# A change to a kernel

A Trainium2 kernel in raw Bass. Each change is traced through the code before it is run; then its result is given, and at the end why.

## The kernel

This version passes the check below. Parts that the changes do not touch are left out, as marked.

~~~python
import concourse.bass as bass
from concourse import mybir
from contextlib import ExitStack
def binary_conv_then_gated_ssm_block(
    nc: bass.Bass,
    x_d: bass.AP,
    conv_k_d: bass.AP,
    w1_d: bass.AP,
    w2_d: bass.AP,
    lsa_d: bass.AP,
    A_d: bass.AP,
    d_w_d: bass.AP,
# ... lines 13 to 20 left out
):
# ... lines 22 to 27 left out
    P = 128
    NB, H, W, C = x_d.shape
    HW = H * W
    NJ = C // P
    GS = C // 32
    RS = 16
    NS = H // RS
    SP = RS * W
    NT = SP // P
    TG = NT // 2
    TP = TG * P
    RT = TP // W
    HB = RT // 2 * W
# ... lines 41 to 46 left out
    KS, PAD = 7, 3
    NST = A_d.shape[1]
    NRED = w1_d.shape[2]
# ... lines 50 to 63 stand in the diff
        def sb(name, shape, dt=fp32):
            return ctx.enter_context(nc.sbuf_tensor(name, shape, dt))
        def pb(name, shape, dt=fp32):
            return ctx.enter_context(nc.psum_tensor(name, shape, dt))
        def sem(name):
            return ctx.enter_context(nc.semaphore(name))
        xt = sb("xt", [P, NJ, HW])
        stage = sb("stage", [P, 4 * SP])
        xin = [stage[:, b * SP:(b + 1) * SP].rearrange("p (t c) -> p t c", c=C) for b in range(3)]
        xm = [stage[:, 3 * SP + b * TP:3 * SP + (b + 1) * TP] for b in range(2)]
# ... lines 74 to 79 stand in the diff
        hsum = sb("hsum", [P, SP])
        squares = hsum[:, 0:SP // 2].bitcast(bf16)
        SQ = TP // 4
        srow = [hsum[:, SP // 2 + b * 2 * SQ:SP // 2 + (b + 1) * 2 * SQ].rearrange("p (a n) -> p a n", a=2)
                for b in range(2)]
        scratch = sb("scratch", [P, 4 * TP], fp16)
# ... lines 86 to 90 left out
        ident = sb("ident", [P, P])
# ... lines 92 to 109 left out
        par = sb("par", [P, NB, 2 * NJ])
# ... lines 111 to 115 left out
        psum = pb("psum", [P, 8 * 512])
        bank = [psum[:, b * 1024:(b + 1) * 1024] for b in range(4)]
# ... lines 118 to 125 left out
        out_strips = out_d.rearrange("b h w c -> b (h w) c")
        def strip(t, j, s):
            return t[:, j, s * SP:(s + 1) * SP]
        NU = H2 // RT
# ... lines 130 to 138 left out
        def banks(t, n):
            return t.rearrange("p (b n) -> p b n", n=512)[:, :, 0:n]
        class Steps:
            def __init__(self, eng, done, base):
                self.eng, self.done, self.base, self.n = eng, done, base, 0
            def __call__(self, ins):
                ins.then_inc(self.done, 1)
                self.n += 1
                self.eng.wait_ge(self.done, self.base + self.n)
        holds = sem("holds")
        def hold(eng, done, value):
            eng.wait_ge(done, value)
            eng.sem_inc(holds, 1)
        scol = sb("scol", [P, 6])
        dcol = sb("dcol", [P, 2])
        states = sb("states", [P, GI])
        lsa = sb("lsa", [H, KS * KS * 2])
# ... lines 156 to 161 stand in the diff
        x_in = [sem(f"x_in{b}") for b in range(3)]
        turned = sem("turned")
# ... lines 164 to 174 left out
        stored = [[sem(f"stored{u}_{j}") for j in range(NJ)] for u in range(NU)]
# ... lines 176 to 199 left out
        SIGN_STEPS = 2 * NJ + NJ * NU
# ... lines 201 to 212 left out
        def turns(b, ring, n):
            return (n + ring - 1 - b) // ring
        with nc.Block() as block:
            @block.sync
            def _(sp):
# ... lines 218 to 239 left out
                def max_out(i):
                    sp.wait_ge(rows_made, i + 1)
                    sp.dma_start(feat_d[1, i, :].rearrange("(b p) -> b p", p=P), pmax_rows[:, :]
                                 ).then_inc(feats_out, 16)
                for dst, src in ((kraw, conv_k_d), (w1, w1_d), (w2, w2_d), (gammas, gamma_d), (betas, beta_d)):
# ... lines 245 to 250 stand in the diff
                    for i in range(GI):
                        sp.dma_start(scol[i * NST:(i + 1) * NST, col:col + 1],
                                     src.rearrange("(n o) -> n o", o=1)).then_inc(p2_params, 16)
# ... lines 254 to 260 stand in the diff
                        sp.wait_ge(turned, i * NTILE + NTILE)
                        for p in range(3):
# ... lines 263 to 265 left out
                        sums_out(i - 2, NS - 1)
                    if channels:
# ... lines 268 to 273 stand in the diff
                        for c in range(4):
                            load_g(i - 1, c)
# ... lines 276 to 304 left out
                for b in range(2):
                    sp.wait_ge(sum_out[b], NB * 16 * turns(b, 2, NS) + 1)
            @block.gpsimd
            def _(pool):
                steps = Steps(pool, consts_made, 0)
                steps(nc.gpsimd.memset(ident[:, :], 0.0))
                steps(nc.gpsimd.affine_select(out=ident[:, :], in_=ident[:, :], compare_op=ALU.not_equal, fill=1.0,
                                              base=0, pattern=[[-1, P]], channel_multiplier=1))
                steps(nc.gpsimd.memset(groups[:, :], 1.0))
                view = groups[:, :].rearrange("p (g c) -> p g c", c=GS)
                steps(nc.gpsimd.affine_select(out=view, in_=view, compare_op=ALU.is_ge, fill=0.0,
                                              base=0, pattern=[[-GS, P // GS], [0, GS]], channel_multiplier=1))
                steps(nc.gpsimd.affine_select(out=view, in_=view, compare_op=ALU.is_ge, fill=0.0,
                                              base=GS - 1, pattern=[[GS, P // GS], [0, GS]], channel_multiplier=-1))
# ... lines 319 to 324 stand in the diff
                for b in range(2):
                    act.sem_inc(sum_out[b], 1)
                def evacuate(i, n, reuse):
# ... lines 328 to 333 left out
                    src = turned_ps(n)[:, 0:TP].rearrange("c (t p) -> c p t", t=TG)
# ... lines 335 to 351 left out
                def inverse_deviation(i):
                    act.wait_ge(var_made, i + 1)
                    nc.scalar.activation(st[:, 6, :], st[:, 5, :], ACT.Ln).then_inc(ln_made, 1)
                    act.wait_ge(ln_made, i + 1)
                    nc.scalar.activation(st[:, 7, :], st[:, 6, :], ACT.Exp, scale=-0.5).then_inc(rstd_made, 1)
# ... lines 357 to 451 left out
            def _(dve):
# ... lines 453 to 456 left out
                steps(nc.vector.tensor_scalar(kval[:, :, :], kval[:, :, :], -2.0, None, ALU.add))
                steps(nc.vector.tensor_reduce(border[:, :], kval[:, :, :], AX, ALU.add))
                steps(nc.vector.tensor_scalar(border[:, :], border[:, :], -HALF, None, ALU.mult))
# ... lines 460 to 465 stand in the diff
                def mean_of_x(i):
                    steps = Steps(dve, mean_steps, i * 2)
# ... lines 468 to 474 left out
                def make_signs(i, u, j):
                    base = i * SIGN_STEPS + (2 * NJ + NJ * u + j if u else 3 * j)
                    if u == 0:
                        row = signs[:, j, 0:1, 1:1 + W]
                        compare(row, (H2 - 1, H2), j, ALU.mult, PACK).then_inc(sign_steps, 1)
                        dve.wait_ge(sign_steps, base + 1)
# ... lines 481 to 483 left out
                        base = base + 2
                    r0 = u * RT
                    rows = signs[:, j, 1 + r0:1 + r0 + RT, 1:1 + W]
                    compare(rows, (H2 + r0, H2 + r0 + RT), j, ALU.mult, PACK).then_inc(sign_steps, 1)
                    dve.wait_ge(sign_steps, base + 1)
                    nc.vector.scalar_tensor_tensor(
                        rows, xt[:, j, r0 * W:(r0 + RT) * W].rearrange("p (h w) -> p h w", w=W),
                        mean0[:, j:j + 1], rows, ALU.is_ge, ALU.add).then_inc(signs_made, 1)
                def add_convolution(i, u, j):
                    k = 2 * u + j
                    b = k % 2
                    base = i * (3 * NU * NJ) + 3 * k
# ... lines 496 to 498 left out
                    dve.wait_ge(unpack_steps, base + 1)
                    nc.vector.tensor_tensor(packed[b], packed[b], low_p[b], ALU.subtract).then_inc(unpack_steps, 1)
# ... lines 501 to 509 left out
                def image_sums(i):
# ... lines 511 to 523 left out
                    dve.sem_inc(sums_made, 1)
                    assert steps.n == ST1
                def image_variance(i):
# ... lines 527 to 534 left out
                    dve.sem_inc(var_made, 1)
                    assert steps.n == ST2
                def attention_inputs(i):
# ... lines 538 to 547 left out
                    dve.sem_inc(fc_in_made, 1)
                    assert steps.n == ST3
                def gate_argument(i):
# ... lines 551 to 553 left out
                    dve.sem_inc(gexp_in, 1)
                    assert steps.n == ST5
                def image_gate(i):
                    steps = Steps(dve, st_steps, i * ST_STEPS + ST1 + ST2 + ST3 + ST5)
                    dve.wait_ge(gexp_made, i + 1)
                    steps(nc.vector.tensor_scalar(st[:, 13, :], st[:, 12, :], 1.0, None, ALU.add))
# ... lines 560 to 566 stand in the diff
                    assert steps.n == ST6
                def max_halves(i, c):
# ... lines 569 to 634 left out
            def _(pe):
# ... lines 636 to 769 left out
                for c in range(NP):
                    pe.wait_ge(averaged, (NB - 1) * NP + (c if c >= 9 else c - 1))
# ... lines 772 to 982 stand in the diff
                    k = min(IB, NB - b * IB)
                    out = s_bank[b // 2][0:H, (b % 2) * 512:(b % 2) * 512 + k * W]
                    for dw in range(KS):
                        for f in range(2):
# ... lines 987 to 1017 stand in the diff
                                        gate_rows[:, s * SP + b * BW:s * SP + (b + 1) * BW], start=True, stop=True)
            return last
# ... lines 1020 to 1026 left out
        arrived3 = [sem(f"arrived3_{s}") for s in range(NS)]
# ... lines 1028 to 1036 left out
        gate_ps3 = [banks(psum[:, b * 2048:(b + 1) * 2048], BW) for b in range(2)]
        U3, Q3 = 3, 4
        with nc.Block() as block:
# ... lines 1040 to 1051 stand in the diff
                step(NIT - 1, False)
            @block.tensor
            def _(pe):
                with pe.Fori(0, NIT) as it:
                    for n in range(NN):
                        pe.wait_ge(arrived3[n % NS], it * 64 + 32 * (n // NS + 1))
                        pe.wait_ge(u_made3, it * (2 * NN) + 2 * (n - 1) + U3)
                        broadcast_gate(gate_ps3[n % 2], n % NS).then_inc(spread3, 1)
            @block.scalar
            def _(act):
                act.sem_inc(squared3, Q3)
                with act.Fori(0, NIT) as it:
                    for n in range(NN):
                        for j in range(NJ):
                            act.wait_ge(u_made3, it * (2 * NN) + 2 * n + j + 1 + U3)
                            u = xc[n % 2][:, j, :]
                            nc.scalar.activation(u, u, ACT.Square,
                                                 accum_out=g2_p[:, j, n % NS:n % NS + 1]).then_inc(squared3, 1)
                act.wait_ge(bn_var, 1)
                nc.scalar.activation(bn[:, 4, :], bn[:, 3, :], ACT.Ln).then_inc(bn_ln, 1)
                act.wait_ge(bn_ln, 1)
                nc.scalar.activation(bn[:, 5, :], bn[:, 4, :], ACT.Exp, scale=-0.5).then_inc(bn_exp, 1)
            @block.vector
            def _(dve):
                dve.sem_inc(u_made3, U3)
# ... lines 1077 to 1111 left out
                dve.sem_inc(bn_var, 1)
# ... lines 1113 to 1117 left out
                scale, shift = bn[:, 6, :], bn[:, 7, :]
# ... lines 1119 to 1125 left out
        arrived4 = [sem(f"arrived4_{s}") for s in range(NS)]
# ... lines 1127 to 1133 left out
        written = [sem(f"written{b}") for b in range(2)]
        gate_ps4 = banks(psum[:, 0:2048], BW)
        out_ps = [psum[:, (4 + b) * 512:(5 + b) * 512] for b in range(4)]
# ... lines 1137 to 1142 stand in the diff
                for s in range(NS):
                    sp.sem_inc(arrived4[s], 32)
                def step(it, more):
# ... lines 1146 to 1155 stand in the diff
                        step(it, True)
                step(NIT - 1, False)
                for b in range(2):
                    sp.wait_ge(written[b], 16 * NS * NIT + W4)
            @block.tensor
            def _(pe):
                def spread(it, n, first=False):
                    pe.wait_ge(arrived4[n % NS], it * 64 + 32 * (n // NS + 1))
                    if not first:
                        pe.wait_ge(u_made4, it * (2 * NN) + 2 * n)
                    broadcast_gate(gate_ps4, n % NS).then_inc(spread4, 1)
                spread(0, 0, True)
                spread(0, 1)
                def step(it, more):
                    for n in range(NN):
                        if n + 2 < NN or more:
                            spread(it, n + 2)
                        pe.wait_ge(x2_made, it * (2 * NN) + 2 * (n + 1) + X4)
                        for k in range(TG):
                            if k != 3:
                                pe.wait_ge(staged, it * (NN * TG) + n * TG + (k if k > 3 else k + 1))
                            for v in range(2):
                                for j in range(NJ):
                                    block_in = slots[n % NS][:, j, :].rearrange("c (p t) -> c t p", t=NT)[:, 2 * k + v, :]
                                    last = nc.tensor.transpose(
                                        out_ps[k % 4][:, v * C + j * P:v * C + (j + 1) * P], block_in, ident[:, :])
                            last.then_inc(turned4, 1)
                step(0, True)
                if NIT > 2:
                    with pe.Fori(1, NIT - 1) as it:
                        step(it, True)
                step(NIT - 1, False)
            @block.scalar
            def _(act):
                act.sem_inc(staged, E4)
                for b in range(2):
                    act.sem_inc(written[b], W4)
                def relu(it, n):
                    h = n // NS % 2
                    for j in range(NJ):
                        act.wait_ge(u_made4, it * (2 * NN) + 2 * n + j + 1)
                        u = xc[n % 2][:, j, :]
                        nc.scalar.activation(u, u, ACT.Relu, bias=bn[:, 7, j:j + 1],
                                             scale=curs[:, h, NJ + j:NJ + j + 1]).then_inc(relu_made, 1)
# ... lines 1200 to 1245 left out
def kernel(**inputs):
# ... lines 1247 to 1250 left out
    C = a["x"].shape[3]
# ... lines 1252 to 1272 left out
        args.append(nc.dram_tensor(name, v.shape, mybir.dt.from_np(v.dtype), kind="ExternalInput").ap())
# ... lines 1274 to 1276 left out
~~~

## The check

Each version is built for the chip and then run in the instruction-level simulator with its race detector on. The run must end, and the outputs must be finite and agree with the reference within bounds. A version can fail by a data race, a semaphore race, a deadlock, NaN or inf, wrong values, a read of memory that it has not written, or a refusal by the build. The simulator fills memory that was never written with NaN and refuses most reads of bytes that still belong to an earlier tile.

## Change 1, to the kernel above

~~~diff
--- before.py
+++ after.py
@@ -50,14 +50,15 @@
     GI = min(P // NST, NB)
     NGRP = NB // GI
     NPQ = HW // P
-    TC = SP
+    TC = 1024
     NQB = -(-NT // 4)
     EPS = 1e-5
     assert HB * 2 == TP and NT % 2 == 0 and NB % GI == 0
     x1_d = nc.dram_tensor("x1_scratch", (NB, NJ, P, HW), fp32, kind="Internal").ap()
     feat_d = nc.dram_tensor("feat_scratch", (2, NB, HW), fp32, kind="Internal").ap()
-    ssm_d = nc.dram_tensor("ssm_scratch", (2, NB, HW), fp32, kind="Internal").ap()
-    y_d = nc.dram_tensor("y_scratch", (NB, HW), fp32, kind="Internal").ap()
+    ssm_d = nc.dram_tensor("ssm_scratch", (NGRP, 3, GI, HW), fp32, kind="Internal").ap()
+    y_d = nc.dram_tensor("y_scratch", (NGRP, 2 * GI, HW), fp32, kind="Internal").ap()
+    bands_d = nc.dram_tensor("bands_scratch", (H, KS * 2 * H), fp32, kind="Internal").ap()
     gate_d = nc.dram_tensor("gate_scratch", (3, NB, HW), bf16, kind="Internal").ap()
     ctx = ExitStack()
     with ctx:
@@ -74,6 +75,8 @@
         xc = [sb(f"xc{b}", [P, NJ, SP]) for b in range(2)]
         xg = [xc[b // 2][:, :, :].rearrange("p j n -> p (j n)")[:, b % 2 * SP:(b % 2 + 1) * SP].rearrange(
             "p (j n) -> p j n", j=NJ) for b in range(4)]
+        bands0 = xc[0][0:H, :, :].rearrange("p j n -> p (j n)")[:, 0:KS * 2 * H].rearrange(
+            "p (d k h) -> p d k h", d=KS, k=2)
         signs_raw = sb("signs", [P, NJ * HP * WP], bf16)
         signs = signs_raw[:, :].rearrange("p (j h w) -> p j h w", j=NJ, h=HP)
         border = sb("border", [P, NJ])
@@ -156,6 +159,9 @@
         shifts = sb("shifts", [H, H + KS - 1])
         params_in = sem("params_in")
         lsa_in = sem("lsa_in")
+        bands_out = sem("bands_out")
+        band_steps = sem("band_steps")
+        p2_consts = sem("p2_consts")
         p2_params = sem("p2_params")
         consts_made = sem("consts_made")
         taps_made = sem("taps_made")
@@ -245,6 +251,7 @@
                     sp.dma_start(dst[:], src).then_inc(params_in, 16)
                 for p in range(3):
                     load_x(0, p)
+                sp.dma_start(lsa[:, :], lsa_d.broadcast_to([H, KS * KS * 2])).then_inc(lsa_in, 16)
                 for p in range(3, NP):
                     load_next_x(0, p)
                 for src, col in ((A_d[0, :], 0), (B_w_d[:, 0], 1), (B_b_d, 2), (C_w_d[:, 0], 3), (C_b_d, 4)):
@@ -254,7 +261,8 @@
                 for src, col in ((d_w_d[0, :], 0), (d_b_d, 1)):
                     sp.dma_start(dcol[:, col:col + 1],
                                  src.rearrange("(n o) -> n o", o=1).broadcast_to([P, 1])).then_inc(p2_params, 16)
-                sp.dma_start(lsa[:, :], lsa_d.broadcast_to([H, KS * KS * 2])).then_inc(lsa_in, 16)
+                sp.wait_ge(band_steps, KS * 2 * KS)
+                sp.dma_start(bands_d, bands0.rearrange("p d k h -> p (d k h)")).then_inc(bands_out, 16)
                 def image(i):
                     more, channels = i + 1 < NB, i >= 1
                     if more:
@@ -268,6 +276,8 @@
                         for u in range(NU):
                             for j in range(NJ):
                                 sp.wait_ge(stored[u][j], i * 16)
+                        if i == 1:
+                            sp.wait_ge(bands_out, 16)
                         if i >= 2:
                             sp.wait_ge(maxed, (i - 1) * NP)
                             sp.wait_ge(summed, (i - 1) * NP)
@@ -319,6 +329,15 @@
                 steps(nc.gpsimd.memset(ones3[:, :], 1.0))
                 steps(nc.gpsimd.memset(signs_raw[:, :], HALF))
                 steps(nc.gpsimd.memset(over_c[:, :], 1.0 / C))
+                steps = Steps(pool, p2_consts, 0)
+                steps(nc.gpsimd.memset(shifts[:, :], 0.0))
+                steps(nc.gpsimd.affine_select(out=shifts[:, :], in_=shifts[:, :], compare_op=ALU.not_equal, fill=1.0,
+                                              base=PAD, pattern=[[-1, H + KS - 1]], channel_multiplier=1))
+                steps(nc.gpsimd.memset(states[:, :], 1.0))
+                steps(nc.gpsimd.affine_select(out=states[:, :], in_=states[:, :], compare_op=ALU.is_ge, fill=0.0,
+                                              base=0, pattern=[[-NST, GI]], channel_multiplier=1))
+                steps(nc.gpsimd.affine_select(out=states[:, :], in_=states[:, :], compare_op=ALU.is_ge, fill=0.0,
+                                              base=NST - 1, pattern=[[NST, GI]], channel_multiplier=-1))
             @block.scalar
             def _(act):
                 nc.scalar.preload_act_table_set("natural_log_exp_and_others")
@@ -460,6 +479,21 @@
                 for j in range(NJ):
                     for t in range(9):
                         steps(nc.vector.tensor_scalar(taps[:, j, t, :], ident[:, :], kval[:, j, t:t + 1], None, ALU.mult))
+                dve.wait_ge(lsa_in, 16)
+                dve.wait_ge(p2_consts, 2)
+                for dh in range(KS):
+                    for m in range(2 * KS):
+                        dw, k = divmod(m, 2)
+                        n, at = dh * 2 * KS + m, (dh * KS + dw) * 2 + k
+                        if dh == 0:
+                            ins = nc.vector.tensor_scalar(bands0[:, dw, k, :], shifts[:, 0:H], lsa[:, at:at + 1],
+                                                          None, ALU.mult)
+                        else:
+                            dve.wait_ge(band_steps, n - 2 * KS + 1)
+                            ins = nc.vector.scalar_tensor_tensor(
+                                bands0[:, dw, k, :], shifts[:, dh:dh + H], lsa[:, at:at + 1], bands0[:, dw, k, :],
+                                ALU.mult, ALU.add)
+                        ins.then_inc(band_steps, 1)
                 def sums_of_x(i):
                     dve.wait_ge(evacuated, i * NTILE + NTILE)
                     nc.vector.tensor_reduce(xsum[:, :], xsum_p[:, :, :], AX, ALU.add).then_inc(xsum_made, 1)
@@ -560,7 +594,7 @@
                     steps(nc.vector.reciprocal(st[:, 14, :], st[:, 13, :]))
                     steps(nc.vector.tensor_tensor(cur[:, 1, :], rs, st[:, 14, :], ALU.mult))
                     steps(nc.vector.tensor_scalar(cur[:, 0, :], m1, -1.0, None, ALU.mult))
-                    steps(nc.vector.tensor_copy(par[:, bass.ds(i, 1), :],
+                    steps(nc.vector.tensor_copy(par[:, bass.ds((i + 1) % NB, 1), :],
                                                 cur[:, :, :].rearrange("p (o a) j -> p o (a j)", o=1)))
                     steps(nc.vector.tensor_tensor(gbias[:, :], cur[:, 0, :], cur[:, 1, :], ALU.mult))
                     dve.sem_inc(gate_in, 1)
@@ -772,211 +806,241 @@
                     channel_sums(NB - 1, c)
                     blocks_back(NB - 1, c)
                 max_rows(NB - 1)
-        flat = xt[:, :, :].rearrange("p j n -> p (j n)")
-        def piece(k, n=SP, parts=P):
-            return flat[0:parts, k * SP:k * SP + n]
-        NQ = NB * NPQ
-        assert NQ <= SP and NB * W <= SP
-        pix = [piece(k, NQ) for k in range(5)]
-        scan_in = [[piece(3 * b + k, TC) for k in range(3)] for b in range(2)]
-        decay, bm, hs = ([piece(k + b, TC) for b in range(2)] for k in (6, 8, 10))
-        cm = [stage[:, 3 * SP:4 * SP], hsum]
-        yrow = [piece(12, TC, GI), piece(13, TC, GI)]
-        carry = sb("carry", [P, 1])
-        bands = stage[0:H, 0:KS * 2 * H].rearrange(
-            "p (d k h) -> p d k h", d=KS, k=2)
+        KP = P // NB
+        NQ = HW // KP
+        assert NQ * 4 <= 4 * SP and NQ <= SP
+        m_px, z_px, e_px, u_px = (stage[:, k * NQ:(k + 1) * NQ] for k in range(4))
+        l_px = hsum[:, 0:NQ]
+        R = GI * NST
+        KR = 3 * GI
+        hs = [stage[0:R, k * TC:(k + 1) * TC] for k in range(2)]
+        ND = 3
+        decay = [stage[0:R, (2 + k) * TC:(3 + k) * TC] for k in range(ND)]
+        yrow = [stage[0:2 * GI, (5 + k) * TC:(6 + k) * TC] for k in range(2)]
+        xcf = [xc[k][:, :, :].rearrange("p j n -> p (j n)") for k in range(2)]
+        NROW = 6
+        rows = [xcf[k // 3][:, k % 3 * TC:(k % 3 + 1) * TC] for k in range(NROW)]
+        w_dx, w_y = xcf[1][:, 3 * TC:3 * TC + KR], xcf[1][:, 3 * TC + 64:3 * TC + 64 + 2 * GI]
+        sel_dx = xcf[0][0:KR, 3 * TC:3 * TC + R]
+        w_dec = xcf[1][:, 3 * TC + 128:3 * TC + 128 + KR]
+        sel_dec = xcf[0][0:KR, 3 * TC + R:3 * TC + 2 * R]
         WQ = W + KS - 1
-        fpad = [xc[k][0:H, :, :].rearrange("p j n -> p (j n)")[:, 0:NB * WQ].rearrange("p (b w) -> p b w", w=WQ)
-                for k in range(2)]
-        s_out, y_in = (signs_raw[0:H, 2 * k * SP:2 * (k + 1) * SP].bitcast(fp32)[:, 0:NB * W] for k in range(2))
-        assert NB * WQ <= NJ * SP
-        split = stage[0:H, SP:3 * SP].bitcast(bf16)[:, 0:3 * NB * W].rearrange(
-            "p (k n) -> p k n", k=3)
-        p2_consts = sem("p2_consts")
+        GW = GI * W
+        signs32 = signs_raw[0:H, :].bitcast(fp32)
+        fpad = [signs32[:, k * NB * WQ:(k + 1) * NB * WQ].rearrange("p (b w) -> p b w", w=WQ) for k in range(2)]
+        s_out = signs32[:, 2 * NB * WQ:2 * NB * WQ + NB * W]
+        bands_flat = scratch[0:H, :].bitcast(fp32)[:, 0:KS * 2 * H]
+        bands = bands_flat.rearrange("p (d k h) -> p d k h", d=KS, k=2)
+        split = scratch[0:H, :].bitcast(bf16)[:, 0:3 * GW].rearrange("p (k n) -> p k n", k=3)
+        y_in = [hsum[0:H, k * GW:(k + 1) * GW] for k in range(2)]
+        order = list(range(NGRP))[::-1]
+        chunks = [(k, g, c0, min(TC, HW - c0)) for k, g in enumerate(order) for c0 in range(0, HW, TC)]
+        NC = len(chunks)
+        NCG = NC // NGRP
         feat_in = sem("feat_in")
         pads_made = sem("pads_made")
         conv_in = sem("conv_in")
+        bands_in = sem("bands_in")
+        weights_made = sem("weights_made")
+        sel_turned = sem("sel_turned")
+        sel_made = sem("sel_made")
         delta_steps = sem("delta_steps")
         delta_act = sem("delta_act")
-        delta_go = sem("delta_go")
-        delta_out = sem("delta_out")
-        chunk_in = [sem(f"chunk_in{b}") for b in range(2)]
+        ssm_out = [sem(f"ssm_out{g}") for g in range(NGRP)]
+        rows_in = [sem(f"rows_in{b}") for b in range(NROW)]
+        dec_made = sem("dec_made")
+        dx_made = sem("dx_made")
         decay_made = sem("decay_made")
-        cm_made = sem("cm_made")
-        bm_made = sem("bm_made")
-        scan_steps = sem("scan_steps")
-        hc_made = sem("hc_made")
+        scanned = sem("scanned")
         y_made = sem("y_made")
         y_evac = sem("y_evac")
         y_out = [sem(f"y_out{b}") for b in range(2)]
         y_back = sem("y_back")
-        band_steps = sem("band_steps")
+        y_steps = sem("y_steps")
+        y_sum = sem("y_sum")
+        y_sig = sem("y_sig")
         s_made = sem("s_made")
         s_sig = sem("s_sig")
-        split_steps = sem("split_steps")
         split_made = sem("split_made")
         gates_out = sem("gates_out")
-        NCH = HW // TC
-        s_bank = bank[2:4]
-        y_ps = banks(psum[0:GI, 0:4 * 512], TC // 4)
+        s_bank = bank[0:2]
+        dx_ps = bank[0:2]
+        dec_ps = bank[2]
+        sel_ps = bank[2]
+        y_ps = bank[3]
         IB = max(1, 512 // W)
         NSB = -(-NB // IB)
+        def halves_of(w):
+            return [(q, min(q + 512, w)) for q in range(0, w, 512)]
         with nc.Block() as block:
-            def store_y(sp, n):
-                g, c = divmod(n, NCH)
-                sp.wait_ge(y_evac, n + 1)
-                sp.dma_start(y_d[g * GI:(g + 1) * GI, c * TC:(c + 1) * TC], yrow[n % 2]).then_inc(y_out[n % 2], 16)
-            def evac_y(act, n):
-                act.wait_ge(y_made, n + 1)
-                if n >= 2:
-                    act.wait_ge(y_out[n % 2], 16 * (n // 2))
-                nc.scalar.activation(yrow[n % 2].rearrange("p (b n) -> p b n", b=4),
-                                     y_ps, ACT.Identity).then_inc(y_evac, 1)
             @block.sync
             def _(sp):
-                sp.dma_start(pix[0].rearrange("p (b q) -> p b q", b=NB),
-                             feat_d[0, :, :].rearrange("b (p q) -> p b q", p=P)).then_inc(feat_in, 16)
+                def store_px(k, t):
+                    for g in order:
+                        sp.dma_start(ssm_d[g, k, :, :].rearrange("i (k n) -> (i k) n", k=KP),
+                                     t[g * GI * KP:(g + 1) * GI * KP, :]).then_inc(ssm_out[g], 16)
+                def load_rows(n):
+                    k, g, c0, w = chunks[n]
+                    b = n % NROW
+                    if n >= NROW:
+                        sp.wait_ge(dx_made, n - NROW + 1)
+                    sp.dma_start(rows[b][0:KR, 0:w],
+                                 ssm_d[g, 0:3, :, c0:c0 + w].rearrange("k i t -> (k i) t")).then_inc(rows_in[b], 16)
+                def store_y(n):
+                    k, g, c0, w = chunks[n]
+                    sp.wait_ge(y_evac, n + 1)
+                    sp.dma_start(y_d[g, :, c0:c0 + w], yrow[n % 2][:, 0:w]).then_inc(y_out[n % 2], 16)
+                def load_y(k):
+                    done = (k + 1) * NCG
+                    for b in range(2):
+                        sp.wait_ge(y_out[b], 16 * turns(b, 2, done))
+                    if k >= 1:
+                        sp.wait_ge(split_made, k)
+                    for q in range(2):
+                        sp.dma_start(y_in[q].rearrange("h (b w) -> h b w", w=W),
+                                     y_d[order[k], q * GI:(q + 1) * GI, :].rearrange("b (h w) -> h b w", w=W)
+                                     ).then_inc(y_back, 16)
+                def store_gates(k):
+                    g = order[k]
+                    sp.wait_ge(split_made, k + 1)
+                    for q in range(3):
+                        sp.dma_start(gate_d[q, g * GI:(g + 1) * GI, :].rearrange("b (h w) -> h b w", w=W),
+                                     split[:, q, :].rearrange("h (b w) -> h b w", w=W)).then_inc(gates_out, 16)
+                sp.dma_start(m_px, feat_d[0, :, :].rearrange("b (k n) -> (b k) n", k=KP)).then_inc(feat_in, 16)
+                sp.dma_start(bands_flat, bands_d).then_inc(bands_in, 16)
                 sp.wait_ge(pads_made, 2)
                 for k in range(2):
                     sp.dma_start(fpad[k][:, :, PAD:PAD + W],
                                  feat_d[k, :, :].rearrange("b (h w) -> h b w", w=W)).then_inc(conv_in, 16)
-                sp.wait_ge(delta_go, 1)
-                for k, t in ((0, pix[4]), (1, pix[1])):
-                    sp.dma_start(ssm_d[k, :, :].rearrange("b (p q) -> p b q", p=P),
-                                 t.rearrange("p (b q) -> p b q", b=NB)).then_inc(delta_out, 16)
-                sp.wait_ge(delta_out, 32)
-                for g in range(NGRP):
-                    for c in range(NCH):
-                        n = g * NCH + c
-                        b = n % 2
-                        if n >= 2:
-                            sp.wait_ge(hc_made, n - 1)
-                        for k, src in ((0, feat_d[0]), (1, ssm_d[0]), (2, ssm_d[1])):
-                            rows = src[g * GI:(g + 1) * GI, c * TC:(c + 1) * TC].rearrange("i (o t) -> i o t", o=1)
-                            sp.dma_start(scan_in[b][k][0:GI * NST, :],
-                                         rows.broadcast_to([GI, NST, TC])).then_inc(chunk_in[b], 16)
-                        if n >= 1:
-                            store_y(sp, n - 1)
-                store_y(sp, NGRP * NCH - 1)
-                for b in range(2):
-                    sp.wait_ge(y_out[b], 16 * ((NGRP * NCH + 1 - b) // 2))
-                sp.dma_start(y_in.rearrange("h (b w) -> h b w", w=W),
-                             y_d.rearrange("b (h w) -> h b w", w=W)).then_inc(y_back, 16)
-                sp.wait_ge(split_made, 1)
-                for k in range(3):
-                    sp.dma_start(gate_d[k, :, :].rearrange("b (h w) -> h b w", w=W),
-                                 split[:, k, :].rearrange("h (b w) -> h b w", w=W)).then_inc(gates_out, 16)
-                sp.wait_ge(gates_out, 48)
-            @block.gpsimd
-            def _(pool):
-                steps = Steps(pool, p2_consts, 0)
-                steps(nc.gpsimd.memset(states[:, :], 1.0))
-                steps(nc.gpsimd.affine_select(out=states[:, :], in_=states[:, :], compare_op=ALU.is_ge, fill=0.0,
-                                              base=0, pattern=[[-NST, GI]], channel_multiplier=1))
-                steps(nc.gpsimd.affine_select(out=states[:, :], in_=states[:, :], compare_op=ALU.is_ge, fill=0.0,
-                                              base=NST - 1, pattern=[[NST, GI]], channel_multiplier=-1))
-                steps(nc.gpsimd.memset(shifts[:, :], 0.0))
-                steps(nc.gpsimd.affine_select(out=shifts[:, :], in_=shifts[:, :], compare_op=ALU.not_equal, fill=1.0,
-                                              base=PAD, pattern=[[-1, H + KS - 1]], channel_multiplier=1))
-                pool.wait_ge(p2_params, 16 * (5 * GI + 2))
-                for n in range(NGRP * NCH):
-                    b = n % 2
-                    pool.wait_ge(chunk_in[b], 48 * (n // 2 + 1))
-                    if n >= 2:
-                        pool.wait_ge(hc_made, n - 1)
-                    R = GI * NST
-                    nc.gpsimd.tensor_scalar(bm[b][0:R], scan_in[b][0][0:R], scol[0:R, 1:2], scol[0:R, 2:3],
-                                            ALU.mult, ALU.add).then_inc(bm_made, 1)
-                    nc.gpsimd.tensor_scalar(cm[b][0:R], scan_in[b][0][0:R], scol[0:R, 3:4], scol[0:R, 4:5],
-                                            ALU.mult, ALU.add).then_inc(cm_made, 1)
+                for k, t, n in ((2, l_px, 6), (1, u_px, 7), (0, e_px, 8)):
+                    sp.wait_ge(delta_steps, n)
+                    store_px(k, t)
+                for g in order:
+                    sp.wait_ge(ssm_out[g], 48)
+                for n in range(NROW):
+                    load_rows(n)
+                for n in range(NC):
+                    if n + NROW < NC:
+                        load_rows(n + NROW)
+                    if n >= 1:
+                        store_y(n - 1)
+                    if n == NCG + 1:
+                        load_y(0)
+                    if n == NCG + 8:
+                        store_gates(0)
+                store_y(NC - 1)
+                load_y(1)
+                store_gates(1)
+                sp.wait_ge(gates_out, 96)
             @block.scalar
             def _(act):
+                act.wait_ge(sel_turned, 1)
+                nc.scalar.activation(sel_dx, sel_ps[0:KR, 0:R], ACT.Identity).then_inc(sel_made, 1)
+                nc.scalar.activation(sel_dec, sel_ps[0:KR, R:2 * R], ACT.Identity).then_inc(sel_made, 1)
+                act.wait_ge(delta_steps, 2)
+                nc.scalar.activation(e_px, e_px, ACT.Exp).then_inc(delta_act, 1)
                 act.wait_ge(delta_steps, 3)
-                nc.scalar.activation(pix[3], pix[2], ACT.Exp, scale=-1.0).then_inc(delta_act, 1)
-                act.wait_ge(delta_steps, 4)
-                nc.scalar.activation(pix[2], pix[4], ACT.Ln).then_inc(delta_act, 1)
-                R = GI * NST
-                act.wait_ge(p2_params, 16 * (5 * GI + 2))
-                for n in range(NGRP * NCH):
-                    b = n % 2
-                    act.wait_ge(chunk_in[b], 48 * (n // 2 + 1))
-                    if n >= 2:
-                        act.wait_ge(hc_made, n - 1)
-                    nc.scalar.activation(decay[b][0:R], scan_in[b][1][0:R], ACT.Exp,
-                                         scale=scol[0:R, 0:1]).then_inc(decay_made, 1)
-                    if n >= 1:
-                        evac_y(act, n - 1)
-                evac_y(act, NGRP * NCH - 1)
+                nc.scalar.activation(l_px, u_px, ACT.Ln).then_inc(delta_act, 1)
                 act.wait_ge(s_made, NSB)
                 for b in range(NSB):
                     k = min(IB, NB - b * IB)
-                    act_last = nc.scalar.activation(s_out[:, b * IB * W:(b * IB + k) * W],
-                                                    s_bank[b // 2][0:H, (b % 2) * 512:(b % 2) * 512 + k * W],
-                                                    ACT.Sigmoid)
-                act_last.then_inc(s_sig, 1)
-                act.wait_ge(y_back, 16)
-                nc.scalar.activation(y_in, y_in, ACT.Sigmoid).then_inc(s_sig, 1)
+                    ins = nc.scalar.activation(s_out[:, b * IB * W:(b * IB + k) * W],
+                                               s_bank[b // 2][0:H, (b % 2) * 512:(b % 2) * 512 + k * W],
+                                               ACT.Sigmoid)
+                ins.then_inc(s_sig, 1)
+                def make_decay(n):
+                    w = chunks[n][3]
+                    act.wait_ge(dec_made, n + 1)
+                    if n >= ND:
+                        act.wait_ge(scanned, n - ND + 1)
+                    nc.scalar.activation(decay[n % ND][:, 0:w], dec_ps[0:R, 0:w], ACT.Exp,
+                                         scale=scol[0:R, 0:1]).then_inc(decay_made, 1)
+                def evac_y(n):
+                    w = chunks[n][3]
+                    act.wait_ge(y_made, n + 1)
+                    if n >= 2:
+                        act.wait_ge(y_out[n % 2], 16 * (n // 2))
+                    nc.scalar.activation(yrow[n % 2][:, 0:w], y_ps[0:2 * GI, 0:w], ACT.Identity).then_inc(y_evac, 1)
+                def sigmoid_y(k):
+                    act.wait_ge(y_sum, k + 1)
+                    nc.scalar.activation(y_in[0], y_in[0], ACT.Sigmoid).then_inc(y_sig, 1)
+                for n in range(NC):
+                    make_decay(n)
+                    if n >= 1:
+                        evac_y(n - 1)
+                    if n == NCG + 6:
+                        sigmoid_y(0)
+                evac_y(NC - 1)
+                sigmoid_y(1)
             @block.vector
             def _(dve):
-                steps = Steps(dve, pads_made, 0)
                 for k in range(2):
-                    steps(nc.vector.memset(fpad[k], 0.0))
+                    nc.vector.memset(fpad[k], 0.0).then_inc(pads_made, 1)
+                dve.wait_ge(p2_params, 16 * (5 * GI + 2))
+                for ins in (
+                        nc.vector.tensor_scalar(w_dx[:, 0:GI], states[:, :], scol[:, 1:2], None, ALU.mult),
+                        nc.vector.tensor_scalar(w_dx[:, GI:2 * GI], states[:, :], scol[:, 2:3], None, ALU.mult),
+                        nc.vector.tensor_scalar(w_y[:, 0:GI], states[:, :], scol[:, 3:4], None, ALU.mult),
+                        nc.vector.tensor_scalar(w_y[:, GI:2 * GI], states[:, :], scol[:, 4:5], None, ALU.mult),
+                        nc.vector.memset(w_dx[:, 2 * GI:3 * GI], 0.0),
+                        nc.vector.memset(w_dec[:, 0:2 * GI], 0.0),
+                        nc.vector.tensor_copy(w_dec[:, 2 * GI:3 * GI], states[:, :])):
+                    ins.then_inc(weights_made, 1)
                 dve.wait_ge(feat_in, 16)
-                dve.wait_ge(p2_params, 16 * (5 * GI + 2))
                 steps = Steps(dve, delta_steps, 0)
-                z, az, e, u = pix[1], pix[2], pix[3], pix[4]
-                steps(nc.vector.tensor_scalar(z, pix[0], dcol[:, 0:1], dcol[:, 1:2], ALU.mult, ALU.add))
-                steps(nc.vector.tensor_scalar(az, z, -1.0, None, ALU.mult))
-                steps(nc.vector.tensor_tensor(az, az, z, ALU.max))
+                steps(nc.vector.tensor_scalar(z_px, m_px, dcol[:, 0:1], dcol[:, 1:2], ALU.mult, ALU.add))
+                steps(nc.vector.scalar_tensor_tensor(e_px, z_px, -1.0, z_px, ALU.mult, ALU.min))
                 dve.wait_ge(delta_act, 1)
-                steps(nc.vector.tensor_scalar(u, e, 1.0, None, ALU.add))
+                steps(nc.vector.tensor_scalar(u_px, e_px, 1.0, None, ALU.add))
+                steps(nc.vector.scalar_tensor_tensor(e_px, u_px, -1.0, e_px, ALU.add, ALU.subtract))
                 dve.wait_ge(delta_act, 2)
-                steps(nc.vector.tensor_scalar(u, u, -1.0, 2.0 ** -24, ALU.add, ALU.max))
-                steps(nc.vector.reciprocal(u, u))
-                steps(nc.vector.tensor_tensor(u, u, e, ALU.mult))
-                steps(nc.vector.tensor_tensor(u, u, az, ALU.mult))
-                steps(nc.vector.scalar_tensor_tensor(u, z, 0.0, u, ALU.max, ALU.add))
-                steps(nc.vector.tensor_tensor(z, u, pix[0], ALU.mult))
-                dve.sem_inc(delta_go, 1)
-                dve.wait_ge(lsa_in, 16)
-                dve.wait_ge(p2_consts, 5)
-                for dh in range(KS):
-                    for m in range(2 * KS):
-                        dw, k = divmod(m, 2)
-                        n, at = dh * 2 * KS + m, (dh * KS + dw) * 2 + k
-                        if dh == 0:
-                            ins = nc.vector.tensor_scalar(bands[:, dw, k, :], shifts[:, 0:H], lsa[:, at:at + 1],
-                                                          None, ALU.mult)
-                        else:
-                            dve.wait_ge(band_steps, n - 2 * KS + 1)
-                            ins = nc.vector.scalar_tensor_tensor(
-                                bands[:, dw, k, :], shifts[:, dh:dh + H], lsa[:, at:at + 1], bands[:, dw, k, :],
-                                ALU.mult, ALU.add)
-                        ins.then_inc(band_steps, 1)
-                R = GI * NST
-                steps = Steps(dve, scan_steps, 0)
-                for n in range(NGRP * NCH):
-                    b = n % 2
-                    dx, h = bm[b][0:R], hs[b][0:R]
-                    dve.wait_ge(chunk_in[b], 48 * (n // 2 + 1))
-                    dve.wait_ge(bm_made, n + 1)
-                    steps(nc.vector.tensor_tensor(dx, dx, scan_in[b][2][0:R], ALU.mult))
+                steps(nc.vector.tensor_tensor(l_px, l_px, e_px, ALU.subtract))
+                steps(nc.vector.scalar_tensor_tensor(l_px, z_px, 0.0, l_px, ALU.max, ALU.add))
+                steps(nc.vector.tensor_tensor(u_px, l_px, m_px, ALU.mult))
+                steps(nc.vector.tensor_tensor(e_px, u_px, m_px, ALU.mult))
+                def scan(n):
+                    k, g, c0, w = chunks[n]
                     dve.wait_ge(decay_made, n + 1)
+                    dve.wait_ge(dx_made, n + 1)
                     if n >= 2:
                         dve.wait_ge(y_made, n - 1)
-                    steps(nc.vector.tensor_tensor_scan(h, decay[b][0:R], dx,
-                                                       0.0 if n % NCH == 0 else carry[0:R, :], ALU.mult, ALU.add))
-                    steps(nc.vector.tensor_copy(carry[0:R, :], h[:, TC - 1:TC]))
-                    dve.wait_ge(cm_made, n + 1)
-                    nc.vector.tensor_tensor(h, h, cm[b][0:R], ALU.mult).then_inc(hc_made, 1)
-                steps = Steps(dve, split_steps, 0)
-                dve.wait_ge(s_sig, 2)
-                steps(nc.vector.tensor_tensor(s_out, s_out, y_in, ALU.add))
-                steps(nc.vector.tensor_copy(split[:, 0, :], s_out))
-                steps(nc.vector.tensor_tensor(s_out, s_out, split[:, 0, :], ALU.subtract))
-                steps(nc.vector.tensor_copy(split[:, 1, :], s_out))
-                steps(nc.vector.tensor_tensor(s_out, s_out, split[:, 1, :], ALU.subtract))
-                nc.vector.tensor_copy(split[:, 2, :], s_out).then_inc(split_made, 1)
+                    if n >= 1:
+                        dve.wait_ge(scanned, n)
+                    nc.vector.tensor_tensor_scan(hs[n % 2][:, 0:w], decay[n % ND][:, 0:w], dx_ps[n % 2][0:R, 0:w],
+                                                 0.0 if c0 == 0 else hs[(n - 1) % 2][:, TC - 1:TC],
+                                                 ALU.mult, ALU.add).then_inc(scanned, 1)
+                YS = 7
+                def join_y(k):
+                    steps = Steps(dve, y_steps, k * YS)
+                    g = order[k]
+                    dve.wait_ge(y_back, 32 * (k + 1))
+                    y0 = y_in[0].rearrange("h (b w) -> h b w", w=W)
+                    steps(nc.vector.tensor_tensor(y0, y0, fpad[0][:, g * GI:(g + 1) * GI, PAD:PAD + W], ALU.mult))
+                    steps(nc.vector.tensor_tensor(y_in[0], y_in[0], y_in[1], ALU.add))
+                    dve.sem_inc(y_sum, 1)
+                def split_gate(k):
+                    steps = Steps(dve, y_steps, k * YS + 2)
+                    g = order[k]
+                    s = s_out[:, g * GW:(g + 1) * GW]
+                    if k == 0:
+                        dve.wait_ge(s_sig, 1)
+                    dve.wait_ge(y_sig, k + 1)
+                    if k >= 1:
+                        dve.wait_ge(gates_out, 48 * k)
+                    steps(nc.vector.tensor_tensor(s, s, y_in[0], ALU.add))
+                    steps(nc.vector.tensor_copy(split[:, 0, :], s))
+                    steps(nc.vector.tensor_tensor(s, s, split[:, 0, :], ALU.subtract))
+                    steps(nc.vector.tensor_copy(split[:, 1, :], s))
+                    steps(nc.vector.tensor_tensor(s, s, split[:, 1, :], ALU.subtract))
+                    nc.vector.tensor_copy(split[:, 2, :], s).then_inc(split_made, 1)
+                for n in range(NC):
+                    scan(n)
+                    if n == NCG + 5:
+                        join_y(0)
+                    if n == NCG + 7:
+                        split_gate(0)
+                join_y(1)
+                split_gate(1)
             @block.tensor
             def _(pe):
                 def convolve(b):
@@ -987,31 +1051,58 @@
                             last = nc.tensor.matmul(out, bands[:, dw, f, :], fpad[f][:, b * IB:b * IB + k, dw:dw + W],
                                                     start=dw == 0 and f == 0, stop=dw == KS - 1 and f == 1)
                     last.then_inc(s_made, 1)
-                pe.wait_ge(band_steps, KS * 2 * KS)
+                pe.wait_ge(weights_made, 7)
+                nc.tensor.transpose(sel_ps[0:KR, 0:R], w_dx, ident[:, :])
+                nc.tensor.transpose(sel_ps[0:KR, R:2 * R], w_dec, ident[:, :]).then_inc(sel_turned, 1)
+                pe.wait_ge(bands_in, 16)
                 pe.wait_ge(conv_in, 16 * 2)
-                R = GI * NST
-                for n in range(NGRP * NCH):
-                    pe.wait_ge(hc_made, n + 1)
+                for b in range(NSB):
+                    convolve(b)
+                pe.wait_ge(sel_made, 2)
+                pe.wait_ge(s_sig, 1)
+                def spread(n):
+                    k, g, c0, w = chunks[n]
+                    b = n % NROW
+                    pe.wait_ge(rows_in[b], 16 * (n // NROW + 1))
+                    if n >= 1:
+                        pe.wait_ge(decay_made, n)
+                    for q0, q1 in halves_of(w):
+                        last = nc.tensor.matmul(dec_ps[0:R, q0:q1], sel_dec, rows[b][0:KR, q0:q1],
+                                                start=True, stop=True)
+                    last.then_inc(dec_made, 1)
+                    if n >= 2:
+                        pe.wait_ge(scanned, n - 1)
+                    for q0, q1 in halves_of(w):
+                        last = nc.tensor.matmul(dx_ps[n % 2][0:R, q0:q1], sel_dx, rows[b][0:KR, q0:q1],
+                                                start=True, stop=True)
+                    last.then_inc(dx_made, 1)
+                def read_out(n):
+                    w = chunks[n][3]
+                    pe.wait_ge(scanned, n + 1)
                     if n >= 1:
                         pe.wait_ge(y_evac, n)
-                    for q in range(4):
-                        last = nc.tensor.matmul(y_ps[:, q, :], states[0:R, :],
-                                                hs[n % 2][0:R, q * (TC // 4):(q + 1) * (TC // 4)],
+                    for q0, q1 in halves_of(w):
+                        last = nc.tensor.matmul(y_ps[0:2 * GI, q0:q1], w_y, hs[n % 2][:, q0:q1],
                                                 start=True, stop=True)
                     last.then_inc(y_made, 1)
-                    if n < NSB:
-                        convolve(n)
+                spread(0)
+                for n in range(NC):
+                    if n + 1 < NC:
+                        spread(n + 1)
+                    read_out(n)
         NN = 2 * NS
         NIT = NB // 2
         assert NB % 2 == 0
-        slots = [flat[:, s * NJ * SP:(s + 1) * NJ * SP].rearrange("p (j n) -> p j n", j=NJ) for s in range(NS)]
+        slots = [xt[:, :, s * SP:(s + 1) * SP] for s in range(NS)]
         gate_rows = signs_raw[0:3, 0:NS * SP]
         BW = SP // 4
+        def load_gate(sp, arrived, i, s):
+            sp.dma_start(gate_rows[:, s * SP:(s + 1) * SP], gate_d[:, i, s * SP:(s + 1) * SP]
+                         ).then_inc(arrived[s], 16)
         def load_slot(sp, arrived, i, s):
             sp.dma_start(slots[s], x1_d[i, :, :, s * SP:(s + 1) * SP].rearrange("j c n -> c j n")
                          ).then_inc(arrived[s], 16)
-            sp.dma_start(gate_rows[:, s * SP:(s + 1) * SP], gate_d[:, i, s * SP:(s + 1) * SP]
-                         ).then_inc(arrived[s], 16)
+            load_gate(sp, arrived, i, s)
         def broadcast_gate(dst, s):
             for b in range(4):
                 last = nc.tensor.matmul(dst[:, b, :], ones3[:, :],
@@ -1040,12 +1131,13 @@
             @block.sync
             def _(sp):
                 for s in range(NS):
-                    load_slot(sp, arrived3, 0, s)
+                    sp.sem_inc(arrived3[s], 16)
+                    load_gate(sp, arrived3, NB - 1, s)
                 def step(it, more):
                     for n in range(NN):
                         if n < NS or more:
                             sp.wait_ge(u_made3, it * (2 * NN) + 2 * (n + 1) + U3)
-                            load_slot(sp, arrived3, it * 2 + n // NS + 1, n % NS)
+                            load_slot(sp, arrived3, it * 2 + n // NS, n % NS)
                 if NIT > 1:
                     with sp.Fori(0, NIT - 1) as it:
                         step(it, True)
@@ -1137,6 +1229,8 @@
         E4, W4, X4 = 3, 1, 2
         def place(it, h):
             return (2 * it + h - 1) % NB if isinstance(it, int) else it * 2 + h - 1
+        def image_at(it, h):
+            return (2 * it + h - 2) % NB if isinstance(it, int) else it * 2 + h - 2
         with nc.Block() as block:
             @block.sync
             def _(sp):
@@ -1146,10 +1240,10 @@
                     for n in range(NN):
                         h, s = divmod(n, NS)
                         sp.wait_ge(staged, it * (NN * TG) + (n + 1) * TG + E4)
-                        sp.dma_start(out_strips[place(it, h), s * SP:(s + 1) * SP, :].rearrange("(p t) c -> p t c", t=NT),
+                        sp.dma_start(out_strips[image_at(it, h), s * SP:(s + 1) * SP, :].rearrange("(p t) c -> p t c", t=NT),
                                      outs[n % 2][:, :, :]).then_inc(written[n % 2], 16)
                         if n < NS or more:
-                            load_slot(sp, arrived4, place(it, h + 1), s)
+                            load_slot(sp, arrived4, image_at(it, h + 1), s)
                 step(0, True)
                 if NIT > 2:
                     with sp.Fori(1, NIT - 1) as it:
~~~

### Trace

1. The diff in order.
- TC becomes 1024. ssm_d, y_d and bands_d get new DRAM shapes.
- bands0 is laid in xc[0]. bands_out, band_steps and p2_consts move to or appear in phase 1.
- The lsa load moves earlier, and sp waits on band_steps and stores the bands. At i == 1 it waits on bands_out.
- Pool makes shifts and states in phase 1, and DVE makes the bands there.
- par is written at (i + 1) % NB.
- Phase 2 is rewritten: stage, hsum, xc, signs_raw, scratch and bank[0..3].
- slots become strips of xt. Phase 3 starts with image NB-1 already held, and phase 4 uses image_at.

2. Shapes. NGRP must be 2, because sp handles load_y(0) and load_y(1) only. The triggers at NCG+8 need a long group. C=256, NST=16, NB=16 and H=W=112 satisfy the printed asserts and serve as a working set, though the caller's shapes are left out: SP=1792, NS=7, HW=12544, GI=8, R=128, KR=24, NCG=13, NC=26, last chunk 256 wide.

3. Do the overlays fit?
- stage holds 4*1792=7168 columns; hs, decay and yrow take (2+3+2)*1024=7168. The pixel tiles take 4*1568=6272.
- xcf is 3584 wide. Rows end at 3072, w_dx is 3072..3096, w_y 3136..3152, w_dec 3200..3224, sel_dx 3072..3200 and sel_dec 3200..3328 in the other half.
- Taking HP as H/2+2 (its line is left out, the sign rows reach 1+H2), signs32 has 6612 columns and s_out ends at 5568.
- bands take 1568 of 1792 fp32 in scratch, split 2688 of 3584 bf16, y_in 1792 of hsum's 1792.
No overlay runs over.

4. Phase 1 bands. Can sp's `wait_ge(band_steps, 98)` deadlock? DVE needs lsa_in, whose DMA precedes load_next_x, and p2_consts 2, which Pool reaches with nothing but its own steps. The update for n=14 waits for 1, and the last, n=97, waits for 84, so each accumulation follows its predecessor. Pool continues to 5, but only its first two increments can meet the wait for 2. bands0 is read by the store; load_g into xc[0] first comes at i == 1, after bands_out 16. Other early users of xc are in left-out lines.

5. Delta. Step 2 gives min(-z,z), ACT Exp gives e, step 3 u=1+e, and step 4 e=(u-1)-e. ACT Ln waits for 3 and writes l_px. Step 5 subtracts the rounding error, step 6 adds max(z,0), step 7 forms delta*m after delta_act 2, and step 8 delta*m*m. The stores wait for 6, 7 and 8, matching l, u, e. Is the missing division by u in the correction harmful? The term is one fp32 rounding, so no. Row order: k=0 is delta*m², weighted by B_w; k=1 is delta*m, weighted by B_b; k=2 is delta, through w_dec. The algebra agrees with (B_w*m+B_b)*delta*m.

6. Can decay or hs overwrite a pixel tile still being stored? Rows load only after `ssm_out[g], 48` for both groups, and PE's dec_made follows rows_in. All three stores have landed.

7. PSUM. sel_ps columns 0..255 of bank[2] are read by ACT; PE waits for sel_made 2 before dec_ps. The convolution has IB=4, NSB=4, filling the four halves of bank[0:2]; PE waits for s_sig 1 before dx_ps. Every matmul is at most 512 wide, one physical bank as the Trainium skill's PSUM page requires. Transposes produce [24,128] in fp32. The scan takes decay from SBUF and dx from PSUM, a single PSUM tensor input, which the same page allows VectorE. Two SBUF starts are all at partition 0.

8. Ring counts.
- n=0: spread(0) waits for rows_in[0] 16, then decay, dx, scan(0).
- n=3: decay slot 0 waits for scanned 1, the reader of slot 0.
- Scan n=2 waits for y_made 1 before overwriting hs[0], and scanned 2 before taking its carry from hs[1].
- load_rows(6) waits for dx_made 1; the dec matmul on the same slot is earlier on PE, and the skill's TensorE page has matmuls completing in order.
- spread(n) waits for decay_made n for single dec_ps, and scanned n-1 for dx_ps[n%2].
- n=25: y_evac 25 precedes the last read_out, and c0 != 0 keeps the carry. At n=13, c0=0 restarts from 0.0, so the short chunk's column 1023 is never used.

9. Does one order starve another? ACT does make_decay(n), evac_y(n-1); PE does spread(n+1), read_out(n). make_decay(n) needs spread(n), issued before read_out(n-1). evac_y(m) needs the store of m-2, issued by sp at m-1 after dx_made m+6 at most. Exactly: sp iteration m-1 loads m+5, waiting for dx_made m, which spread(m-1) gives. No cycle.

10. The joins. sp at n=14 has stored chunk 13 already, then waits y_out[1] for 96. Could chunk 13's increments meet that? evac_y(13) itself waited for 96, so it was reached before that store was issued. y_out[0] waits for 112: seven even chunks 0..12. join_y(0) follows scan(18); sigmoid_y(0) follows evac_y(18), and split_gate(0) follows scan(20), whose make_decay(20) follows the sigmoid. store_gates(0) at 21 waits for split_made 1. y_steps: 2+5=7 agrees with YS. load_y(1) waits for split_made 1 before replacing y_in; split is rewritten only after gates_out 48; the final wait is 96=2*48.

11. join_y reads fpad[0] written by DMA with no conv_in wait on DVE. PE waited conv_in 32 before any dx_made, and scan waited dx_made, so the order is transitive. split overlays bands; s_sig 1 follows all convolutions.

12. Rotation. par index p holds image p-1 mod 16. Phase 3 position 0 is image 15, already in xt, with its gate loaded; arrived3 is 16+16=32. xt's last contents being x1 rests on left-out lines, but nothing in new phase 2 writes xt. After position 2it+h the slot gets position 2it+h+1, image 2it+h: the printed index. Position 15 is image 14.

13. Phase 4. image_at(0,0)=14, then 15, then 0; the last, image_at(7,1), is 13. place(0,0)=15 indexes par for image 14, and position 1 gives par 0, image 15. Stores and parameters agree. Is `(i + 1) % NB` a register expression? `i + 1 < NB` as a Python condition in sp's image suggests unrolled integers; the DVE loop is left out.

14. Forecast: no printed line fails. The riskiest new access is phase 3 reading xt in place with rotated par, closed by `load_gate(sp, arrived3, NB - 1, s)` and the (i + 1) % NB write. What remains is hidden lines that could use xc early or the old slot layout. A pass is expected.

Verdict before the run: it passes the check (chance of passing: 84 in 100).

### Result

The version passed the check. It also gave the right result on a Trainium2 chip.

## Why change 1 passed

A near version failed with a data race:

~~~text
RaceCondition: Single-core race (core 0)
WRITE(stage) without proper synchronization with prior op READ(stage) that updates ssm_out0 to 48, but this WRITE only waited on ssm_out0 >= 32. The prior op is SDMA packets on HWDGE queue of SP (qSPDynamicHW) engines 0,1,2,3,4,5,6,7,8,9,10,11,12,13,14,15 (#844 on engine 0).
Prior Instruction I-25934 :  SP DMACopy out=[dt.float32@ssm_scratch_set:[[1568, 64], [1, 1568]]] in=[dt.float32@stage_set+3136:[[7168, 64], [1, 1568]]] queue=qSPDynamicHW mode=Copy oob_is_err=True cce_op=AluOpType.bypass single_packet=False ant_dge_precooked=False  update:S[ssm_out0]+=16
[cut]
~~~

From that version to this one:

~~~diff
--- before.py
+++ after.py
@@ -883,6 +883,4 @@
                     k, g, c0, w = chunks[n]
                     b = n % NROW
-                    if c0 == 0:
-                        sp.wait_ge(ssm_out[g], 48)
                     if n >= NROW:
                         sp.wait_ge(dx_made, n - NROW + 1)
@@ -918,4 +916,6 @@
                     sp.wait_ge(delta_steps, n)
                     store_px(k, t)
+                for g in order:
+                    sp.wait_ge(ssm_out[g], 48)
                 for n in range(NROW):
                     load_rows(n)
~~~

The riskiest spot is `stage`. It holds the pixel tiles `u_px` and `e_px`, which `store_px` reads by DMA, and is then reused for `hs`, `decay` and `yrow`. The rule is from the Trainium skill's DMA page: only the full completion count shows that a transfer has landed, and order on a queue does not replace it.

The passing code puts `for g in order: sp.wait_ge(ssm_out[g], 48)` before the first `load_rows`. ACT writes `decay` after `dec_made`, PE makes that after `rows_in`, and the rows are issued after all three stores of both groups.

The near version waited only where `c0 == 0`, for that chunk's own group. With `order` reversed, chunk 0 waited for group 1, and `ssm_out[0]` at 48 was awaited only at chunk 13. The message names the third store of group 0: 64 partitions, offset 3136 = 2 × 1568, which is `e_px`, columns 3136 to 4703. The writer is not named. It is likely `make_decay(1)`, since `decay[1]` covers 3072 to 4095 and chunk 1 comes long before chunk 13. The message credits it with only `ssm_out0 >= 32`. The two hunks move exactly this wait. No chip run of the near version is given.

The trace in hindsight. The forecast was right. Step 6 decided it: it asked whether `decay` or `hs` could overwrite a tile still being stored, and closed it with the wait for both groups, the line the near version lacked.

Step 9 is false in "after dx_made m+6 at most": sp iteration m-1 loads chunk m+5 and waits for `dx_made` m, as its next sentence says.

Recounted and sound: `y_out` 112 and 96, band waits 1 and 84, images 14, 15, 0 and 13. The message confirms 1568, 64 and 7168.

Steps 2, 3, 4, 12 and 13 rested partly on left-out lines: the shapes, `HP`, early users of `xc`, the contents of `xt`, and the kind of `i`. The pass shows that none of these caused a fault on the checked input; it does not show the left-out lines themselves.

To carry over. When one buffer is read by several DMA stores counted on per-group semaphores and then reused whole, check that the first overwrite follows the full count of every group, not only of the group whose data is loaded next.
